# A change to a kernel

A Trainium2 kernel in Tile for eight cores. Each change is traced through the code before it is run; then its result is given, and at the end why.

## The inputs

From the reference program:

~~~python
kernel_name = 'mk_audio_tower_d1_tok_audfeat768_r4_543824'
~~~

The reference program's inputs, by name, type and shape, before any split over the cores:

~~~text
x: bfloat16 [4, 750, 192]
L0_tok_w: bfloat16 [192, 1]
L0_tok_b: bfloat16 [1]
L0_attn_w_qkv: bfloat16 [576, 192]
L0_attn_b_qkv: bfloat16 [576]
L0_attn_w_proj: bfloat16 [192, 192]
L0_attn_b_proj: bfloat16 [192]
L0_ffn_norm1_w: bfloat16 [192]
L0_ffn_w_qkv: bfloat16 [192, 1152]
L0_ffn_w_out: bfloat16 [768, 192]
L0_ffn_norm2_w: bfloat16 [192]
L0_ffn_w_router: bfloat16 [192, 16]
L0_ffn_w_gate_up: bfloat16 [16, 192, 768]
L0_ffn_w_down: bfloat16 [16, 384, 192]
~~~

## The kernel

This version passes the check below. Parts that the changes do not touch are left out, as marked.

~~~python
import numpy as np
import concourse.bass as bass
from concourse.replica_groups import get_hbm_peer
from concourse import mybir
F32 = mybir.dt.float32
F32R = mybir.dt.float32r
F16 = mybir.dt.float16
BF = mybir.dt.bfloat16
U32 = mybir.dt.uint32
AF = mybir.ActivationFunctionType
OP = mybir.AluOpType
AX = mybir.AxisListType
NT = 525
NQ = 263
NQP = 264
TPT = 125
NJ = 6
BIG = -1e30
def input_shard_spec():
    return {"x": (("core_a", "core_b"), None, None)}
def _bf(a):
    import ml_dtypes
    return np.asarray(a, dtype=np.float32).astype(ml_dtypes.bfloat16)
def _positions(half):
    own = [2 * i + half for i in range(262)] + [524]
    oth = [2 * i + 1 - half for i in range(262)]
    return np.array(own[:256] + oth[:256] + own[256:] + oth[256:])
def _tables():
# ... lines 29 to 31 left out
    T = {}
# ... lines 33 to 115 left out
    G = {}
    sel = np.zeros((64, 128), np.float32)
    selp = np.zeros((64, 256), np.float32)
# ... lines 119 to 134 left out
    qsc = np.ones((128, 6), np.float32)
    sc4 = np.ones((128, 3), np.float32)
    nlo = np.zeros((128, 2), np.float32)
# ... lines 138 to 145 left out
        for hf in range(2):
# ... lines 147 to 152 left out
    wpm = np.ones((128, 1), np.float32)
# ... lines 154 to 175 left out
    v4 = np.zeros((128, 128), np.float32)
# ... lines 177 to 180 left out
def kernel(tc, ins, outs):
# ... lines 182 to 187 left out
    V, S, PE, GP = nc.vector, nc.scalar, nc.tensor, nc.gpsimd
    with tc.sbuf_pool(name="cst", bufs=1) as cp, tc.sbuf_pool(name="wk", bufs=2) as wk, \
            tc.psum_pool(name="ps", bufs=1) as pp:
        ph1 = tc.sbuf_pool(name="ph1", bufs=1)
        p1 = ph1.__enter__()
        def psA(shape, dt=F32, name="psA"):
            return pp.tile(shape, dt, name=name, tag="A", bufs=2)
        def psS(shape, dt=F32, name="psS"):
            t = pp.tile([128, 1024], dt, name=name, tag="S", bufs=2)
            if len(shape) == 2:
                return t[:, 0:shape[1]]
            return t[:, 0:shape[1] * shape[2]].rearrange("p (a b) -> p a b", a=shape[1])
        def psC(shape, dt=F32, name="psC"):
            if dt == F32 and len(shape) == 2 and shape[0] == 128:
                return pp.tile([128, 512], dt, name=name, tag="C", bufs=2)[:, 0:shape[1]]
            return pp.tile(shape, dt, name=name, tag="C", bufs=2)
        def warm(t, n):
            for _ in range(n):
                PE.matmul(t[:, 264:512], eyeb, gb[:, 0:248], start=False, stop=True, skip_group_check=True)
        psB = psA
        ph0 = tc.sbuf_pool(name="ph0", bufs=1)
        p0 = ph0.__enter__()
        S.preload_act_table_set("natural_log_exp_and_others")
        xt = p1.tile([TPT, NJ, 192], BF, name="xt")
        nc.sync.dma_start(out=xt[:], in_=ins["x"][0].rearrange("(t p) c -> p t c", p=TPT))
        wtok = p1.tile([TPT, 192], BF, name="wtok")
        nc.scalar.dma_start(out=wtok[:], in_=ins["L0_tok_w"][:, :].rearrange("c o -> o c").to_broadcast([TPT, 192]))
        btok = p1.tile([TPT, 1], BF, name="btok")
        nc.scalar.dma_start(out=btok[:], in_=ins["L0_tok_b"][:].unsqueeze(0).to_broadcast([TPT, 1]))
        gf = cp.tile([128, G["f32"].shape[1]], F32, name="gf")
# ... lines 218 to 220 left out
        qsc = gf[:, o:o + 6]; o += 6
        sc4 = gf[:, o:o + 3]; o += 3
        nlo = gf[:, o:o + 2]; o += 2
        kbm = gf[:, o:o + 8].rearrange("p (h j) -> p h j", h=2); o += 8
        m4 = gf[:, o:o + 4]; o += 4
        wpm = gf[:, o:o + 1]; o += 1
# ... lines 227 to 229 left out
        gb = cp.tile([128, G["bf"].shape[1]], BF, name="gb")
        nc.scalar.dma_start(out=gb[:], in_=gd["bf"][:, :])
        eyeb, selb, selp = gb[:, 0:128], gb[0:64, 128:256], gb[0:64, 256:512]
# ... lines 233 to 235 left out
        gh = cp.tile([128, 128], F16, name="gh")
        nc.sync.dma_start(out=gh[:], in_=gd["f16"][:, :])
        eyeh = gh[:, 0:128]
        def tload(k, shape, dt):
            t = p0.tile(shape, dt, name="t_" + k) if k == "posrow" else (cp if k in ("cs", "mask", "mask_s2") else p1).tile(shape, dt, name="t_" + k)
            src = td[k]
            if len(shape) == 2:
                nc.sync.dma_start(out=t[:], in_=src[bass.ds(pid, 1), :, :].rearrange("o p f -> (o p) f"))
            else:
                nc.sync.dma_start(out=t[:], in_=src[bass.ds(pid, 1), :, :, :].rearrange("o p a f -> (o p) a f"))
            return t
        posrow = tload("posrow", [128, NT], F16)
        wq = p0.tile([64, 9, 256], BF, name="wq")
        nc.scalar.dma_start(out=wq[:, :, 0:192], in_=ins["L0_attn_w_qkv"][:, :].rearrange("(t p) c -> p t c", p=64))
        rowt = p1.tile([128, 1046], F16, name="rowt")
# ... lines 251 to 254 left out
        bq = p1.tile([64, 9], BF, name="bq")
# ... lines 256 to 259 left out
        v4in = p1.tile([128, 128], F32, name="v4in")
        nc.sync.dma_start(out=v4in[:], in_=gd["v4ones"][:, :])
        wpn = p1.tile([96, 2, 192], BF, name="wpn")
        nc.sync.dma_start(out=wpn[:], in_=ins["L0_attn_w_proj"][:, :].rearrange("(t p) c -> p t c", p=96))
        vaug = [p1.tile([128, 3, 640], F32R, name=f"vaug{t}") for t in range(4)]
        wqk2 = p1.tile([128, 3, 1152], BF, name="wqk2")
# ... lines 266 to 270 left out
        bpr = cp.tile([1, 192], BF, name="bpr")
        nc.sync.dma_start(out=bpr[:], in_=ins["L0_attn_b_proj"][:].unsqueeze(0))
        n1b = cp.tile([128, 192], BF, name="n1b")
        nc.sync.dma_start(out=n1b[:], in_=ins["L0_ffn_norm1_w"][:].unsqueeze(0).to_broadcast([128, 192]))
        n2b = cp.tile([128, 192], BF, name="n2b")
# ... lines 276 to 280 left out
        wo = cp.tile([128, 12, 192], BF, name="wo")
# ... lines 282 to 284 left out
        wr = cp.tile([128, 2, 16], BF, name="wr")
# ... lines 286 to 288 left out
        wga = cp.tile([128, 16, 768], BF, name="wga")
# ... lines 290 to 292 left out
        zf = cp.tile([128, 128], F32, name="zf")
        V.memset(zf[:], 0.0)
        prod = p0.tile([128, 1152], F32, name="prod")
        junk = cp.tile([128, 512], BF, name="junk")
        jb = p0.tile([128, 768], BF, name="jb")
        V.tensor_tensor(prod[:TPT].rearrange("p (t c) -> p t c", t=NJ), xt[:], wtok[:].unsqueeze(1).to_broadcast([TPT, NJ, 192]), OP.mult)
        s1 = p0.tile([TPT, 72], F32, name="s1")
        V.tensor_reduce(s1[:], prod[:TPT].rearrange("p (a b) -> p a b", b=16), AX.X, OP.add)
        sc = p1.tile([TPT, NJ], F32, name="sc")
        V.tensor_reduce(sc[:], s1[:].rearrange("p (a b) -> p a b", b=12), AX.X, OP.add)
        V.tensor_scalar(sc[:], sc[:], btok[:], None, OP.add)
        srow = p0.tile([TPT, 750], F32, name="srow")
        for hh in range(2):
            pt = psA([TPT, 375])
            for t3 in range(3):
                t = hh * 3 + t3
                PE.transpose(pt[:, t3 * TPT:(t3 + 1) * TPT], sc[:, t:t + 1].to_broadcast([TPT, TPT]), eye[0:TPT, 0:TPT])
            S.copy(srow[:, hh * 375:(hh + 1) * 375], pt[:])
        st = p1.tile([TPT, NJ, 6], F32, name="st")
        mv = p1.tile([TPT, NJ, 2], F32, name="mv")
        rstd = p1.tile([TPT, NJ], F32, name="rstd")
        for t in range(NJ):
            V.bn_stats(st[:, t], xt[:, t])
        for t in range(NJ):
            V.bn_aggr(mv[:, t], st[:, t])
        epst = cp.tile([128, 3], F32, name="epst")
        GP.memset(epst[:, 2:3], 1e-5 * 1e-6)
        GP.memset(epst[:, 0:1], 1e-5)
        GP.memset(epst[:, 1:2], 1e-6)
        S.activation(rstd[:], mv[:, :, 1], AF.Ln, bias=epst[0:TPT, 0:1])
        S.activation(rstd[:], rstd[:], AF.Exp, scale=-0.5)
        nmr = p1.tile([TPT, NJ], F32, name="nmr")
        GP.tensor_tensor(nmr[:], mv[:, :, 0], rstd[:], OP.mult)
        GP.tensor_scalar(nmr[:], nmr[:], -1.0, None, OP.mult)
        af = p0.tile([TPT, NJ, 192], F32, name="af")
        ahl = p0.tile([TPT, NJ, 384], F16, name="ahl")
        for t in range(NJ):
            S.activation(af[:, t], xt[:, t], AF.Identity, scale=rstd[:, t:t + 1], bias=nmr[:, t:t + 1])
            GP.tensor_copy(ahl[:, t, 0:192], af[:, t])
            GP.tensor_tensor(ahl[:, t, 192:384], af[:, t], ahl[:, t, 0:192], OP.subtract)
        rk = p1.tile([TPT, 3, NJ], F32, name="rk")
        V.memset(rk[:], 0.0)
        for t in range(NJ):
            if t:
                V.tensor_scalar(jb[:TPT, 0:TPT * t], srow[:, 0:TPT * t], sc[:, t:t + 1], 0.0, OP.is_ge, OP.add, accum_out=rk[:, 0, t:t + 1])
            V.tensor_scalar(jb[:TPT, TPT * t:750], srow[:, TPT * t:750], sc[:, t:t + 1], 0.0, OP.is_gt, OP.add, accum_out=rk[:, 1, t:t + 1])
            V.scalar_tensor_tensor(junk[:TPT, 0:TPT], srow[:, TPT * t:TPT * (t + 1)], sc[:, t:t + 1], lt[0:TPT, 0:TPT], OP.is_equal, OP.mult, accum_out=rk[:, 2, t:t + 1])
        rank = p1.tile([TPT, NJ], F32, name="rank")
        V.tensor_tensor(rank[:], rk[:, 0], rk[:, 1], OP.add)
        V.tensor_tensor(rank[:], rank[:], rk[:, 2], OP.add)
        P = p1.tile([TPT, NJ, NT], BF, name="P")
        for t in range(NJ):
            V.tensor_scalar(P[:, t], posrow[0:TPT], rank[:, t:t + 1], None, OP.is_equal)
        V.tensor_copy(wq[:, :, 192:256], wq[:, :, 0:64])
        bqc = p1.tile([128, 9], F32, name="bqc")
        pt = psA([128, 9])
        PE.matmul(pt[:], selb, bq[:], start=True, stop=True)
        V.tensor_copy(bqc[:], pt[:])
        bqq = p1.tile([128, 6], F32, name="bqq")
        pt = psA([128, 6])
        for hf in range(2):
            PE.matmul(pt[:, 3 * hf:3 * hf + 3], selp[:, 128 * hf:128 * hf + 128], bq[:, 0:3], start=True, stop=True)
        V.tensor_tensor(bqq[:], pt[:].rearrange("p (h g) -> p g h", h=2), qsc.rearrange("p (g h) -> p g h", g=3), OP.mult)
        wqt = p1.tile([128, 6, 3, 256], BF, name="wqt")
        for t in range(6):
            pt = psS([128, 3, 256])
            for m in range(3):
                PE.matmul(pt[:, m, :], wq[:, t, 64 * (m == 2) + 128 * (m == 1):64 * (m == 2) + 128 * (m == 1) + 128], selp, start=True, stop=True)
            S.copy(wqt[:, t], pt[:])
        wvt = p1.tile([128, 3, 192], BF, name="wvt")
        for m in range(3):
            pt = psA([128, 192])
            for t in range(3):
                PE.matmul(pt[:, 64 * t:64 * t + 64], wq[:, 6 + t, 64 * (m == 2) + 128 * (m == 1):64 * (m == 2) + 128 * (m == 1) + 128], eyeb[0:64, 0:64], start=True, stop=True)
            S.copy(wvt[:, m], pt[:])
        wpa = p1.tile([128, 3, 192], BF, name="wpa")
        wpd = p0.tile([96, 2, 3, 4, 2, 16], BF, name="wpd")
        for r in range(2):
            S.copy(wpd[:, :, :, :, r, :], wpn[:].rearrange("p t (g j d) -> p t g j d", g=3, j=4))
        for g in range(3):
            pt = psA([128, 192])
            for t in range(2):
                PE.matmul(pt[:, 96 * t:96 * t + 96], wpd[:, t, g].rearrange("p j r d -> p (j r d)"), eyeb[0:96, 0:96], start=True, stop=True)
            V.tensor_scalar(wpa[:, g], pt[:], wpm, None, OP.mult)
        onec = cp.tile([128, 128], F32, name="onec")
        GP.memset(onec[:], 1.0)
        for t in range(4):
            GP.memset(vaug[t][:].bitcast(F32), 0.0)
            GP.tensor_copy(vaug[t][:].rearrange("p g (j f) -> p (g j) f", j=4)[:, :, 31], onec[:, 0:12])
        v4 = p1.tile([128, 3, 4, 32], F32R, name="v4")
        for g in range(3):
            GP.tensor_copy(v4[:, g], v4in[:].rearrange("p (j f) -> p j f", j=4))
        wqd = cp.tile([128, 3, 15, 160], BF, name="wqd")
        def build_wqd(h0, h1):
            n = h1 - h0
            for k in range(3):
                w4 = wqk2[:, k, 64 * h0:64 * h1].rearrange("p (h a two) -> p h a two", two=2, a=32)
                for par, blocks in ((0, 3), (1, 2)):
                    dst = wqd[:, k, h0:h1, :].rearrange("p h (b a) -> p h b a", b=5)[:, :, par::2, :]
                    S.copy(dst, w4[:, :, :, par].unsqueeze(2).to_broadcast([128, n, blocks, 32]))
        aT = p1.tile([128, 3, NT], F16, name="aT")
        for m in range(3):
            pt = psA([128, 512])
            for t in range(NJ):
                PE.matmul(pt[:], ahl[:, t, m * 128:(m + 1) * 128], P[:, t, 0:512], start=(t == 0), stop=(t == NJ - 1))
            S.copy(aT[:, m, 0:512], pt[:])
        pt = psA([128, 3, 16])
        for m in range(3):
            for t in range(NJ):
                PE.matmul(pt[:, m, 0:13], ahl[:, t, m * 128:(m + 1) * 128], P[:, t, 512:525], start=(t == 0), stop=(t == NJ - 1))
        V.tensor_copy(aT[:, :, 512:525], pt[:, :, 0:13])
        aT4 = p1.tile([128, 3, 4, 32], F16, name="aT4")
        GP.memset(aT4[:], 0.0)
        for j in range(4):
            V.tensor_copy(aT4[:, :, j, 0:13], pt[:, :, 0:13])
# ... lines 408 to 410 left out
        QSTa = p1b.tile([128, 6, 288], F32R, name="QSTa")
        QST = [QSTa[:, p, 0:NQP] for p in range(6)]
        QM = [p1b.tile([128, NQP], F32R, name=f"QM{p}") for p in range(6)]
        KSTa = p1b.tile([128, 6, 544], F32R, name="KSTa")
        KST = [KSTa[:, p] for p in range(6)]
        KB = [p1b.tile([128, 4, 32], F32R, name=f"KB{p}") for p in range(6)]
        QB1 = [p1b.tile([128, 4, 32], F32R, name=f"QB1{p}") for p in range(6)]
        Ma = p1b.tile([128, 12, 128], BF, name="Ma")
        GP.tensor_copy(KSTa[:, :, 525:544], zf[:, 0:19].unsqueeze(1).to_broadcast([128, 6, 19]))
        GP.tensor_copy(QSTa[:, :, 263:288], zf[:, 0:25].unsqueeze(1).to_broadcast([128, 6, 25]))
        V.memset(Ma[:], 0.0)
        def qkv(p):
            g, hf = p // 2, p % 2
            ws = slice(128 * hf, 128 * hf + 128)
            pq = psC([128, NQP])
            for m in range(3):
                PE.matmul(pq[:, 0:256], wqt[:, g, m, ws], aT[:, m, 0:256], start=(m == 0), stop=False, skip_group_check=True)
            PE.matmul(pq[:, 0:256], exs[:, 0], eqr[:, 0:256], start=False, stop=True, skip_group_check=True)
            for m in range(3):
                PE.matmul(pq[:, 256:263], wqt[:, g, m, ws], aT[:, m, 512:519], start=(m == 0), stop=False, skip_group_check=True)
            PE.matmul(pq[:, 256:263], exs[:, 0], eqr[:, 256:263], start=False, stop=True, skip_group_check=True)
            tq = wk.tile([128, NQP], F32, name="tq")
            S.activation(tq[:, 0:263], pq[:, 0:263], AF.Identity, scale=qsc[:, p:p + 1], bias=bqq[:, p:p + 1])
            V.tensor_copy(QST[p][:, 0:263], tq[:, 0:263])
            V.scalar_tensor_tensor(QST[p][:, 0:263], QST[p][:, 0:263].bitcast(F32), nlo[:, 0:1], tq[:, 0:263], OP.mult, OP.add)
            GP.tensor_tensor(QB1[p][:], QSTa[:, p, 256:288].bitcast(F32).unsqueeze(1).to_broadcast([128, 4, 32]),
                             kbm[:, hf].unsqueeze(2).to_broadcast([128, 4, 32]), OP.mult)
            pk = psS([128, 528])
            for c0, cn in ((0, 512), (512, 13)):
                for m in range(3):
                    PE.matmul(pk[:, c0:c0 + cn], wqt[:, 3 + g, m, ws], aT[:, m, c0:c0 + cn], start=(m == 0), stop=False)
                PE.matmul(pk[:, c0:c0 + cn], exs[:, 1], ekr[:, c0:c0 + cn], start=False, stop=True)
            S.copy(KST[p][:, 0:525], pk[:, 0:525])
            V.scalar_tensor_tensor(KST[p][:, 0:525], KST[p][:, 0:525].bitcast(F32), nlo[:, 1:2], pk[:, 0:525], OP.mult, OP.add)
            GP.tensor_tensor(KB[p][:], KST[p][:, 512:544].bitcast(F32).unsqueeze(1).to_broadcast([128, 4, 32]),
                             kbm[:, hf].unsqueeze(2).to_broadcast([128, 4, 32]), OP.mult)
        def vproj1(t):
            pv = psA([128, 192])
            for m in range(3):
                PE.matmul(pv[:], aT[:, m, t * 128:(t + 1) * 128], wvt[:, m], start=(m == 0), stop=(m == 2))
            va = vaug[t][:].rearrange("p g (j f) -> p g j f", j=4)
            pv4 = pv[:].rearrange("p (g j d) -> p g j d", g=3, j=4)
            S.copy(va[:, :, :, 0:16], pv4)
            V.tensor_tensor(va[:, :, :, 16:31], pv4[:, :, :, 0:15], va[:, :, :, 0:15].bitcast(F32), OP.subtract)
        def vtail():
            pv = psA([128, 192])
            for m in range(3):
                PE.matmul(pv[:], aT4[:, m].rearrange("p a b -> p (a b)"), wvt[:, m], start=(m == 0), stop=(m == 2))
            pv4 = pv[:].rearrange("p (g j d) -> p g j d", g=3, j=4)
            v4t = wk.tile([128, 3, 4, 16], F32, name="v4t", bufs=1)
            for g in range(3):
                V.tensor_tensor(v4t[:, g], pv4[:, g], m4.unsqueeze(2).to_broadcast([128, 4, 16]), OP.mult)
                V.tensor_copy(v4[:, g, :, 0:16], v4t[:, g])
                V.tensor_tensor(v4[:, g, :, 16:31], v4t[:, g, :, 0:15], v4[:, g, :, 0:15].bitcast(F32), OP.subtract)
        qrange = [(0, 128), (128, 263), (0, 128), (128, 263)]
        coff = [0, 128, 263, 391]
# ... lines 467 to 470 left out
        def s_steps(g):
            mx = [None, None]
            def head(qt):
                def f():
                    p4 = psA([128, 4, 14])
                    for hf in range(2):
                        PE.matmul(p4[:].rearrange("p a b -> p (a b)"), QST[2 * g + hf][:, qt * 128:(qt + 1) * 128],
                                  KB[2 * g + hf][:, :, 0:14], start=(hf == 0), stop=(hf == 1))
                    mx[qt] = wk.tile([128, 4], F32, name="mx", bufs=4)
                    V.tensor_reduce(mx[qt][:], p4[:, :, 0:13], AX.X, OP.max)
                return f
            def main(p, qt):
                def f():
                    M = mxs[p][qt]
                    ps = [psA([128, 512]) for a in range(2)]
                    for a in range(2):
                        rs = slice(64 * a, 64 * a + 64)
                        PE.matmul(ps[a][:], QST[p][rs, qt * 128:(qt + 1) * 128], KST[p][rs, 0:512], start=True, stop=True)
                    for a in range(2):
                        j = 2 * (p % 2) + a
                        V.tensor_tensor_reduce(junk[:, 0:512], ps[a][:], corr_s[:, qt], 1.0, mx[qt][:, j:j + 1], OP.add, OP.max, M[:, 64 * a + 18:64 * a + 19])
                return f
            def q2():
                mx2 = wk.tile([128, 2], F32, name="mx2")
                ps = psA([128, 512])
                ps2 = psA([128, 16])
                for hf in range(2):
                    PE.matmul(ps[:], QB1[2 * g + hf][:].rearrange("p a b -> p (a b)"), KST[2 * g + hf][:, 0:512], start=(hf == 0), stop=(hf == 1))
                for hf in range(2):
                    PE.matmul(ps2[:, 0:14], QB1[2 * g + hf][:].rearrange("p a b -> p (a b)"), KST[2 * g + hf][:, 512:526], start=(hf == 0), stop=(hf == 1))
                V.tensor_tensor_reduce(junk[:, 0:512], ps[:], corr_s2[:, 0:512], 1.0, -3e38, OP.add, OP.max, mx2[:, 0:1])
                V.tensor_tensor_reduce(junk[:, 0:13], ps2[:, 0:13], corr_s2[:, 512:525], 1.0, mx2[:, 0:1], OP.add, OP.max, mx2[:, 1:2])
                mx2s[g] = mx2
            def qm():
                mx2 = mx2s[g]
                for hf in range(2):
                    p = 2 * g + hf
                    L2 = wk.tile([128, 128], BF, name="L2")
                    V.tensor_scalar(L2[:], selm[:, hf], mx2[:, 1:2], None, OP.mult)
                    pm = psA([128, NQP])
                    for qt in range(2):
                        PE.matmul(pm[:, 128 * qt:128 * qt + 128], mxs[p][qt], neyeb, start=True, stop=True)
                    PE.matmul(pm[:, 256:264], L2[:], r7, start=True, stop=True)
                    V.tensor_tensor(QM[p][:], QST[p].bitcast(F32), pm[:], OP.add)
            st = [head(0)] + [main(2 * g + h, 0) for h in range(2)] + [head(1), q2] + [main(2 * g + h, 1) for h in range(2)] + [qm]
            return st
        pos_ = {}
        def st_unit(p, tp, step):
            g = p // 2
            Ps = []
            ps = [psS([128, 2, 512]) for a in range(2)]
            for k in range(2):
                t = tp + 2 * k
                for a in range(2):
                    rs = slice(64 * a, 64 * a + 64)
                    PE.matmul(ps[a][:, k, 0:NQP], KST[p][rs, t * 128:(t + 1) * 128], QM[p][rs, :], start=True, stop=False, skip_group_check=True)
            if step is not None:
                step()
            for a in range(2):
                for k in range(2):
                    t = tp + 2 * k
                    q0, q1 = qrange[t]
                    PE.matmul(ps[a][:, k, q0:q1], eyeh, corr_t[:, coff[t]:coff[t] + q1 - q0], start=False, stop=True, skip_group_check=True)
                Pt = wk.tile([128, 2, NQP], F32R, name="Pt2", bufs=3)
                S.activation(Pt[:], ps[a][:, :, 0:NQP], AF.Exp, scale=float(slope[2 * p + a]))
                Ps.append(Pt)
            def pv():
                if g not in pos_:
                    pos_[g] = psC([128, 512])
                po = pos_[g][:, 0:NQP]
                for a in range(2):
                    j = 2 * (p % 2) + a
                    for k in range(2):
                        PE.matmul(po[:], vaug[tp + 2 * k][:, g, 128 * j:128 * (j + 1)], Ps[a][:, k], start=(p % 2 == 0 and tp == 0 and a == 0 and k == 0), stop=False)
                warm(pos_[g], 2)
            return pv
        def st_t4(g, step):
            if step is not None:
                step()
            ps = psS([128, NQP])
            for hf in range(2):
                PE.matmul(ps[:], KB[2 * g + hf][:].rearrange("p a b -> p (a b)"), QM[2 * g + hf][:], start=(hf == 0), stop=False, skip_group_check=True)
            PE.matmul(ps[:, 256:264], eyeh, corr_t4[:], start=False, stop=True, skip_group_check=True)
            Pt = wk.tile([128, 2, NQP], F32R, name="Pt2", bufs=3)
            S.activation(Pt[:, 0], ps[:], AF.Exp, scale=sc4[:, g:g + 1])
            def pv():
                po = pos_[g][:, 0:NQP]
                PE.matmul(po[:], v4[:, g].rearrange("p j f -> p (j f)"), Pt[:, 0], start=False, stop=True)
                Os = wk.tile([128, NQP], F32, name="Os")
                V.tensor_copy(Os[:], po[:])
                pb = psC([128, NQP])
                PE.matmul(pb[:], bcl, Os[:], start=True, stop=True)
                rl = wk.tile([128, NQP], F32, name="rl")
                S.activation(rl[:], pb[:], AF.Ln)
                S.activation(rl[:], rl[:], AF.Exp, scale=-1.0)
                Xo = wk.tile([128, NQP], F32, name="Xo")
                GP.tensor_tensor(Xo[:], Os[:], rl[:], OP.mult)
                X1 = wk.tile([128, NQP], F16, name="X1", bufs=3)
                V.tensor_scalar(X1[:], Xo[:], bqc[:, 6 + g:7 + g], None, OP.add)
                X2 = wk.tile([128, NQP], F16, name="X2", bufs=3)
                V.scalar_tensor_tensor(X2[:], Xo[:], bqc[:, 6 + g:7 + g], X1[:], OP.add, OP.subtract)
                X1s[g], X2s[g] = X1, X2
            return pv
        def interleave(units, steps, lag, pend):
            n = 0
            for i, u in enumerate(units):
                pend.append(u(steps[n] if n < len(steps) else None))
                n += 1
                while n < min(len(steps), 2 * (i + 1)):
                    steps[n]()
                    n += 1
                while len(pend) > lag:
                    pend.pop(0)()
        qkv(0)
        qkv(1)
        s0 = s_steps(0)
        order = [s0[0], lambda: qkv(2), s0[1], s0[2], lambda: qkv(3), s0[3], s0[4], lambda: vproj1(0), lambda: vproj1(1),
                 s0[5], lambda: qkv(4), s0[6], lambda: vproj1(2), lambda: vproj1(3), s0[7], vtail, lambda: qkv(5)]
        for f in order:
            f()
        KBt = [cp.tile([128, 528], F32R, name=f"KBt{g}") for g in range(3)]
        onesr = cp.tile([128, 128], F32R, name="onesr")
        GP.tensor_copy(onesr[:], onec[:, 0:128])
        for g in range(3):
            GP.tensor_copy(KBt[g][64:128, :], zf[64:128, 0:1].to_broadcast([64, 528]))
            GP.tensor_copy(KBt[g][64:65, :], onec[64:65, 0:1].to_broadcast([1, 528]))
            GP.tensor_copy(KBt[g][0:64, 525:528], zf[0:64, 0:3])
        wv2 = cp.tile([128, 3, 192], BF, name="wv2")
        GP.tensor_copy(wv2[:], wqk2[:, :, 960:1152])
        build_wqd(0, 4)
        build_wqd(12, 15)
        build_wqd(4, 8)
        build_wqd(8, 12)
        pend = []
        for g in range(3):
            us = [lambda step, p=2 * g + h, tp=tp: st_unit(p, tp, step) for h in range(2) for tp in range(2)] + [lambda step, g=g: st_t4(g, step)]
            interleave(us, s_steps(g + 1) if g < 2 else [], 1, pend)
        for f in pend:
            f()
        ones1 = cp.tile([1, 128], BF, name="ones1")
        GP.memset(ones1[:], 1.0)
        qts = [(0, 128, 0), (128, 128, 128), (256, 7, 512)]
        n1T = cp.tile([128, 3, NQP], F16, name="n1T")
        GP.memset(n1T[:, :, 263:264], 0.0)
        h2 = cp.tile([128, 3, 192], F32, name="h2")
        a2 = cp.tile([128, 3, 192], F32, name="a2")
        mv2 = wk.tile([128, 3, 2], F32, name="mv2", bufs=1)
# ... lines 618 to 620 left out
        for i, (q0, nq, pc) in enumerate(qts):
            ph = psS([128, 192]) if i < 2 else psA([128, 192])
            phs.append(ph)
            for t in range(NJ):
                PE.matmul(ph[0:nq], P[:, t, pc:pc + nq], xt[:, t], start=(t == 0), stop=False)
            PE.matmul(ph[0:nq], ones1[:, 0:nq], bpr[:], start=False, stop=False)
            for g in range(3):
                PE.matmul(ph[0:nq], X1s[g][:, q0:q0 + nq], wpa[:, g], start=False, stop=False)
                PE.matmul(ph[0:nq], X2s[g][:, q0:q0 + nq], wpa[:, g], start=False, stop=(g == 2))
            S.copy(h2[0:nq, i], ph[0:nq])
            st2 = wk.tile([128, 6], F32, name="st2")
            V.bn_stats(st2[0:nq], ph[0:nq])
            V.bn_aggr(mv2[0:nq, i], st2[0:nq])
        sm = wk.tile([128, 4, 3], F32, name="smln")
        S.activation(sm[:, 0], mv2[:, :, 1], AF.Ln, scale=1.0 + 1e-6, bias=epst[:, 2:3])
        S.activation(sm[:, 1], sm[:, 0], AF.Exp, scale=-0.5)
        nf = wk.tile([128, 3, 192], F32, name="nf", bufs=1)
        nh = wk.tile([128, 3, 384], F16, name="nh", bufs=1)
# ... lines 639 to 654 left out
        wgb = pw.tile([128, 8, 768], BF, name="wgb")
        wd = pw.tile([128, 16, 576], BF, name="wd")
        s16t = pw.tile([128, 16, 128], F16, name="s16t")
        every = cp.tile([128, 3, NQP], F16, name="every")
# ... lines 659 to 667 left out
        KA = [p2.tile([128, 528], F32R, name=f"KA{g}") for g in range(3)]
        V2 = [p2.tile([128, 3, 128], F32R, name=f"V2_{t}") for t in range(5)]
        QAg = {}
        QBb = [p2.tile([128, 4, NQP], F32R, name=f"QB{k}") for k in range(2)]
# ... lines 672 to 675 left out
        def qalloc(g):
            QAg[g] = p2.tile([128, 4, NQP], F32R, name="QA", bufs=2)
# ... lines 678 to 681 left out
        nt = p2.tile([128, 3, 16], F16, name="nt")
# ... lines 683 to 686 left out
        def dup(h, m, k):
            return wqd[:, m, h, 32 * k:32 * k + 128]
        def proj_rope(h, rhs, n, cos, sin, add):
# ... lines 690 to 695 left out
            ta = p2.tile([128, 272], F32, name="ta", bufs=2)
            tb = p2.tile([128, 272], F32, name="tb", bufs=2)
# ... lines 698 to 701 left out
        def kproj(g, piece):
            n = (264, 262)[piece]
            rhs = (n1T, every)[piece]
            cs_ = (csq, cso)[piece]
            ta = proj_rope(12 + g, rhs[:, :, 0:n], n, cs_[:, 0, 0:n], cs_[:, 1, 0:n], V)
            for c0, t0, w in (((0, 0, 256), (512, 256, 7)), ((256, 0, 256), (519, 256, 6)))[piece]:
                S.copy(KA[g][:, c0:c0 + w], ta[:, t0:t0 + w])
                GP.tensor_copy(KBt[g][0:64, c0:c0 + w], KA[g][0:64, c0:c0 + w].bitcast(F32))
                V.tensor_tensor(KA[g][64:128, c0:c0 + w], ta[64:128, t0:t0 + w], KA[g][64:128, c0:c0 + w].bitcast(F32), OP.subtract)
        def vproj(t):
            nk = 128 if t < 4 else 13
            src_ = (n1T[:, :, t * 128:t * 128 + 128] if t < 2 else
                    every[:, :, (t - 2) * 128:(t - 2) * 128 + 128] if t < 4 else nt[:, :, 0:13])
            pv = psA([128, 192])
            for m in range(3):
                PE.matmul(pv[0:nk], src_[:, m], wv2[:, m], start=(m == 0), stop=(m == 2))
            pv3 = pv[0:nk].rearrange("p (g d) -> p g d", g=3)
            S.copy(V2[t][0:nk, :, 0:64], pv3)
            V.tensor_tensor(V2[t][0:nk, :, 64:128], pv3, V2[t][0:nk, :, 0:64].bitcast(F32), OP.subtract)
        def qproj(h, use_pool):
            if h % 4 == 0:
                qalloc(h // 4)
            QA, QB = QAg[h // 4][:, h % 4], QBg[h // 4][:, h % 4]
            ta = proj_rope(h, n1T, NQP, csq[:, 0], csq[:, 1], GP if use_pool else V)
            S.copy(QA, ta[:, 0:NQP])
            (GP if use_pool else V).tensor_tensor(QB[0:64], ta[0:64, 0:NQP], QA[0:64].bitcast(F32), OP.subtract)
        def s2_steps(g):
            mm = p2.tile([128, 2, 4], BF, name="mm", bufs=2)
            def smax(hh):
                def f():
                    h = 4 * g + hh
                    for qt in range(2):
                        ps = psA([128, 512])
                        nk = 256 if qt == 0 else 512
                        for kk in range(1 if qt == 0 else 2):
                            PE.matmul(ps[:, 256 * kk:256 * kk + 256], QAg[g][:, h % 4, qt * 128:(qt + 1) * 128],
                                      KA[g][:, 0:512].rearrange("p (a b c) -> p a b c", a=2, b=2)[:, :, kk, :], start=True, stop=True)
                        V.tensor_tensor_reduce(junk[:, 0:nk], ps[:, 0:nk], mask_s[:, 512 - nk:512], 1.0, -3e38, OP.add, OP.max, mm[:, qt, hh:hh + 1])
                return f
            def q2():
                m28 = p2.tile([28, 2], F32, name="m28", bufs=2)
                m28b = p2.tile([28, 1], BF, name="m28b", bufs=2)
                q28 = p2.tile([128, 28], F32R, name="q28", bufs=2)
                V.tensor_copy(q28[:].rearrange("p (a b) -> p a b", a=4), QAg[g][:, :, 256:263].bitcast(F32))
                ps = psA([128, 512])
                PE.matmul(ps[0:28], q28[:], KA[g][:, 0:512], start=True, stop=True)
                V.tensor_reduce(m28[:, 0:1], ps[0:28], AX.X, OP.max)
                ps = psA([128, 16])
                PE.matmul(ps[0:28, 0:14], q28[:], KA[g][:, 512:526], start=True, stop=True)
                V.tensor_tensor_reduce(junk[0:28, 0:14], ps[0:28, 0:14], mask_s2[:], 1.0, m28[:, 0:1], OP.add, OP.max, m28b[:, 0:1])
                return m28b
            def fin_():
                m28b = q2()
                for qt in range(2):
                    pmr = psA([128, 512])
                    for hh in range(4):
                        PE.matmul(pmr[64:65, hh * 128:(hh + 1) * 128], mm[:, qt, hh:hh + 1], neyeb, start=True, stop=True)
                    S.copy(QBg[g][64:65, :, qt * 128:(qt + 1) * 128], pmr[64:65, :].rearrange("p (a b) -> p a b", a=4))
                pmr2 = psA([128, 32])
                PE.matmul(pmr2[64:65, 0:28], m28b[:], neyeb[0:28, 0:28], start=True, stop=True)
                S.copy(QBg[g][64:65, :, 256:263], pmr2[64:65, 0:28].rearrange("p (a b) -> p a b", a=4))
            return [smax(hh) for hh in range(4)] + [fin_]
        X12 = [None] * 12
        def qk2(out_, g, h, t, q0, nk=128, first=True):
            PE.matmul(out_, KA[g][:, t * 128:t * 128 + nk], QAg[g][:, h % 4, q0:NQP], start=first, stop=False, skip_group_check=True)
            PE.matmul(out_, KBt[g][:, t * 128:t * 128 + nk], QBg[g][:, h % 4, q0:NQP], start=False, stop=False, skip_group_check=True)
        def unit_a(h):
            g = h // 4
            ps = psS([128, 2, 512])
            for k in range(2):
                qk2(ps[:, k, 0:NQP], g, h, 2 * k, 0)
            for k in range(2):
                PE.matmul(ps[:, k, 0:128], eyeb, mask_t[:, 128 * k:128 * k + 128], start=False, stop=True, skip_group_check=True)
            Pa = p2.tile([128, 2, NQP], F32R, name="Pa", bufs=2)
            S.activation(Pa[:], ps[:, :, 0:NQP], AF.Exp, scale=0.125)
            return Pa
        def unit_b(h):
# ... lines 779 to 786 left out
            Pb = p2.tile([128, 2, 136], F32R, name="Pb", bufs=2)
            P4 = p2.tile([13, 8], F32R, name="P4", bufs=2)
# ... lines 789 to 791 left out
        def pv2(h, Pa, psb, Pb, P4):
# ... lines 793 to 797 left out
                def st(t, nk=128):
                    return V2[t][0:nk, g] if w is None else w[0:nk]
# ... lines 800 to 805 left out
            rl = p2.tile([128, NQP], F32, name="rl2", bufs=3)
            S.activation(rl[:], pl, AF.Ln)
            S.activation(rl[:], rl[:], AF.Exp, scale=-1.0)
            Y = p2.tile([64, NQP], F32, name="Y", bufs=3)
# ... lines 810 to 813 left out
        def normed(h, Z, rl):
            GP.tensor_tensor(Z[:], Z[:], rl[0:64], OP.mult)
            X = p2.tile([128, NQP], F16, name="X12", bufs=12)
            V.tensor_copy(X[0:64], Z[:])
            GP.tensor_tensor(X[64:128], Z[:], X[0:64], OP.subtract)
            X12[h] = X
# ... lines 820 to 862 left out
        xT = cp.tile([128, 2, NQP], F16, name="xT")
        xlT = cp.tile([128, 2, NQP], F16, name="xlT")
        GP.memset(xT[:], 0.0)
        xz = cp.tile([128, 2, NQP], F16, name="xz")
        GP.memset(xz[:], 0.0)
        cT = cp.tile([128, NQP], F16, name="cT")
        GP.memset(cT[:], 0.0)
        h3 = p2.tile([128, 3, 192], F32, name="h3")
        res = cp.tile([128, 3, 192], F32, name="res")
        ss = p2.tile([128, 4, 3], F32, name="ss")
        GP.memset(ss[:], 1.0)
        lg = p2.tile([128, 3, 16], F32, name="lg")
        GP.memset(lg[:], 0.0)
        mf = p2.tile([128, 3, 192], F32, name="mf")
        mh = p2.tile([128, 3, 512], F16, name="mh")
# ... lines 878 to 907 left out
        m8 = p2.tile([128, 3, 8], F32, name="m8")
        i8 = p2.tile([128, 3, 8], U32, name="i8")
        for i in range(3):
            V.max(m8[:, i], lg[:, i])
        fi = p2.tile([128, 3, 8], F32, name="fi")
# ... lines 913 to 920 left out
        c1 = p2.tile([128, 3, 16], F32, name="c1")
        c2 = p2.tile([128, 3, 16], F32, name="c2")
        i3 = iota16.unsqueeze(1).to_broadcast([128, 3, 16])
        def bc3(k):
            return fi[:, :, k:k + 1].to_broadcast([128, 3, 16])
# ... lines 926 to 929 left out
        cb = p2.tile([128, 3, 16], F16, name="cb")
# ... lines 931 to 939 left out
        facc_ = pp.tile([128, 1024], F32, name="facc", tag="S", bufs=2)
# ... lines 941 to 943 left out
        hst = [p3.tile([128, 3, 384], F16, name=f"hs{k}") for k in range(2)]
        for k in range(2):
            GP.memset(hst[k][:, :, NQP:384], 0.0)
        def xprep(e):
            cbp = psA([128, NQP])[:]
            PE.matmul(cbp, s16t[:, e], cT[:], start=True, stop=True, skip_group_check=True)
            cb_ = p3.tile([128, NQP], F16, name="cbs", bufs=2)
            S.copy(cb_[:], cbp)
            xe = p3.tile([128, 2, NQP], F16, name="xe", bufs=3)
            GP.tensor_tensor(xe[:, 0], xT[:, 0], cb_[:], OP.mult)
            GP.tensor_tensor(xe[:, 1], xz[:, e % 2], cb_[:], OP.mult)
            return xe
        def gate_up(e, xe):
# ... lines 957 to 959 left out
            for f in range(3):
# ... lines 961 to 969 left out
                sg = p3.tile([128, NQP], F16, name="sg", bufs=3)
# ... lines 971 to 973 left out
        def down(e, hs):
            for i, (q0, nq, pc) in enumerate(qts):
                for f in range(3):
                    PE.matmul(facc[i], hs[:, f, q0:q0 + 128], wd[:, e, 192 * f:192 * (f + 1)],
                              start=(e == 0 and f == 0 and i != 1), stop=(e == 15 and f == 2), skip_group_check=True)
# ... lines 979 to 988 left out
        fin = p3.tile([128, 3, 192], BF, name="fin")
# ... lines 990 to 992 left out
        allo = p3.tile([128, 8, 576], BF, name="allo")
# ... lines 994 to 1011 left out
~~~

## The check

Each version is built for the chip and then run in the instruction-level simulator with its race detector on. The run must end, and the outputs must be finite and agree with the reference within bounds. A version can fail by a data race, a semaphore race, a deadlock, NaN or inf, wrong values, a read of memory that it has not written, or a refusal by the build. The simulator fills memory that was never written with NaN and refuses most reads of bytes that still belong to an earlier tile. Tile gives a tile its slot at its first write; tiles of one tag take their slots in the order in which the code first writes them, while other ready work may be reordered; a deadlock over slots is found when the kernel is built.

## Change 1, to the kernel above

~~~diff
--- before.py
+++ after.py
@@ -319,17 +319,6 @@
         GP.memset(epst[:, 2:3], 1e-5 * 1e-6)
         GP.memset(epst[:, 0:1], 1e-5)
         GP.memset(epst[:, 1:2], 1e-6)
-        S.activation(rstd[:], mv[:, :, 1], AF.Ln, bias=epst[0:TPT, 0:1])
-        S.activation(rstd[:], rstd[:], AF.Exp, scale=-0.5)
-        nmr = p1.tile([TPT, NJ], F32, name="nmr")
-        GP.tensor_tensor(nmr[:], mv[:, :, 0], rstd[:], OP.mult)
-        GP.tensor_scalar(nmr[:], nmr[:], -1.0, None, OP.mult)
-        af = p0.tile([TPT, NJ, 192], F32, name="af")
-        ahl = p0.tile([TPT, NJ, 384], F16, name="ahl")
-        for t in range(NJ):
-            S.activation(af[:, t], xt[:, t], AF.Identity, scale=rstd[:, t:t + 1], bias=nmr[:, t:t + 1])
-            GP.tensor_copy(ahl[:, t, 0:192], af[:, t])
-            GP.tensor_tensor(ahl[:, t, 192:384], af[:, t], ahl[:, t, 0:192], OP.subtract)
         rk = p1.tile([TPT, 3, NJ], F32, name="rk")
         V.memset(rk[:], 0.0)
         for t in range(NJ):
@@ -343,28 +332,79 @@
         P = p1.tile([TPT, NJ, NT], BF, name="P")
         for t in range(NJ):
             V.tensor_scalar(P[:, t], posrow[0:TPT], rank[:, t:t + 1], None, OP.is_equal)
-        V.tensor_copy(wq[:, :, 192:256], wq[:, :, 0:64])
-        bqc = p1.tile([128, 9], F32, name="bqc")
-        pt = psA([128, 9])
-        PE.matmul(pt[:], selb, bq[:], start=True, stop=True)
-        V.tensor_copy(bqc[:], pt[:])
-        bqq = p1.tile([128, 6], F32, name="bqq")
-        pt = psA([128, 6])
-        for hf in range(2):
-            PE.matmul(pt[:, 3 * hf:3 * hf + 3], selp[:, 128 * hf:128 * hf + 128], bq[:, 0:3], start=True, stop=True)
-        V.tensor_tensor(bqq[:], pt[:].rearrange("p (h g) -> p g h", h=2), qsc.rearrange("p (g h) -> p g h", g=3), OP.mult)
-        wqt = p1.tile([128, 6, 3, 256], BF, name="wqt")
-        for t in range(6):
-            pt = psS([128, 3, 256])
+        with tc.manual_schedule(engines={mybir.EngineType.PE, mybir.EngineType.Activation, mybir.EngineType.Pool}):
+            V.tensor_copy(wq[:, :, 192:256], wq[:, :, 0:64])
+            bqc = p1.tile([128, 9], F32, name="bqc")
+            pt = psA([128, 9])
+            PE.matmul(pt[:], selb, bq[:], start=True, stop=True)
+            V.tensor_copy(bqc[:], pt[:])
+            bqq = p1.tile([128, 6], F32, name="bqq")
+            pt = psA([128, 6])
+            for hf in range(2):
+                PE.matmul(pt[:, 3 * hf:3 * hf + 3], selp[:, 128 * hf:128 * hf + 128], bq[:, 0:3], start=True, stop=True)
+            V.tensor_tensor(bqq[:], pt[:].rearrange("p (h g) -> p g h", h=2), qsc.rearrange("p (g h) -> p g h", g=3), OP.mult)
+            wqt = p1.tile([128, 6, 3, 256], BF, name="wqt")
+            pw_ = psC([128, 512])
+            PE.matmul(pw_[:], eyeb, gb[:, 0:512], start=True, stop=True)
+            def wq_prep(t):
+                pt = psS([128, 3, 256])
+                for m in range(3):
+                    PE.matmul(pt[:, m, :], wq[:, t, 64 * (m == 2) + 128 * (m == 1):64 * (m == 2) + 128 * (m == 1) + 128], selp, start=True, stop=True)
+                S.copy(wqt[:, t], pt[:])
+                warm(pw_, 3)
+            wq_prep(0)
+            wq_prep(1)
+            S.activation(rstd[:], mv[:, :, 1], AF.Ln, bias=epst[0:TPT, 0:1])
+            S.activation(rstd[:], rstd[:], AF.Exp, scale=-0.5)
+            nmr = p1.tile([TPT, NJ], F32, name="nmr")
+            GP.scalar_tensor_tensor(nmr[:], mv[:, :, 0], -1.0, rstd[:], OP.mult, OP.mult)
+            af = p0.tile([TPT, NJ, 192], F32, name="af")
+            ahl = p0.tile([TPT, NJ, 384], F16, name="ahl")
+            for t in range(NJ):
+                S.activation(af[:, t], xt[:, t], AF.Identity, scale=rstd[:, t:t + 1], bias=nmr[:, t:t + 1])
+                GP.tensor_copy(ahl[:, t, 0:192], af[:, t])
+                GP.tensor_tensor(ahl[:, t, 192:384], af[:, t], ahl[:, t, 0:192], OP.subtract)
+            for t in range(2, 6):
+                wq_prep(t)
+            wvt = p1.tile([128, 3, 192], BF, name="wvt")
             for m in range(3):
-                PE.matmul(pt[:, m, :], wq[:, t, 64 * (m == 2) + 128 * (m == 1):64 * (m == 2) + 128 * (m == 1) + 128], selp, start=True, stop=True)
-            S.copy(wqt[:, t], pt[:])
-        wvt = p1.tile([128, 3, 192], BF, name="wvt")
-        for m in range(3):
-            pt = psA([128, 192])
-            for t in range(3):
-                PE.matmul(pt[:, 64 * t:64 * t + 64], wq[:, 6 + t, 64 * (m == 2) + 128 * (m == 1):64 * (m == 2) + 128 * (m == 1) + 128], eyeb[0:64, 0:64], start=True, stop=True)
-            S.copy(wvt[:, m], pt[:])
+                pt = psA([128, 192])
+                for t in range(3):
+                    PE.matmul(pt[:, 64 * t:64 * t + 64], wq[:, 6 + t, 64 * (m == 2) + 128 * (m == 1):64 * (m == 2) + 128 * (m == 1) + 128], eyeb[0:64, 0:64], start=True, stop=True)
+                S.copy(wvt[:, m], pt[:])
+            warm(pw_, 8)
+            onec = cp.tile([128, 128], F32, name="onec")
+            GP.memset(onec[:], 1.0)
+            for t in range(4):
+                GP.memset(vaug[t][:].bitcast(F32), 0.0)
+                GP.tensor_copy(vaug[t][:].rearrange("p g (j f) -> p (g j) f", j=4)[:, :, 31], onec[:, 0:12])
+            v4 = p1.tile([128, 3, 4, 32], F32R, name="v4")
+            for g in range(3):
+                GP.tensor_copy(v4[:, g], v4in[:].rearrange("p (j f) -> p j f", j=4))
+            wqd = cp.tile([128, 3, 15, 160], BF, name="wqd")
+            def build_wqd(h0, h1):
+                n = h1 - h0
+                for k in range(3):
+                    w4 = wqk2[:, k, 64 * h0:64 * h1].rearrange("p (h a two) -> p h a two", two=2, a=32)
+                    for par, blocks in ((0, 3), (1, 2)):
+                        dst = wqd[:, k, h0:h1, :].rearrange("p h (b a) -> p h b a", b=5)[:, :, par::2, :]
+                        S.copy(dst, w4[:, :, :, par].unsqueeze(2).to_broadcast([128, n, blocks, 32]))
+            build_wqd(0, 4)
+            aT = p1.tile([128, 3, NT], F16, name="aT")
+            for m in range(3):
+                pt = psA([128, 512])
+                for t in range(NJ):
+                    PE.matmul(pt[:], ahl[:, t, m * 128:(m + 1) * 128], P[:, t, 0:512], start=(t == 0), stop=(t == NJ - 1))
+                S.copy(aT[:, m, 0:512], pt[:])
+            pt = psA([128, 3, 16])
+            for m in range(3):
+                for t in range(NJ):
+                    PE.matmul(pt[:, m, 0:13], ahl[:, t, m * 128:(m + 1) * 128], P[:, t, 512:525], start=(t == 0), stop=(t == NJ - 1))
+            V.tensor_copy(aT[:, :, 512:525], pt[:, :, 0:13])
+            aT4 = p1.tile([128, 3, 4, 32], F16, name="aT4")
+            GP.memset(aT4[:], 0.0)
+            for j in range(4):
+                V.tensor_copy(aT4[:, :, j, 0:13], pt[:, :, 0:13])
         wpa = p1.tile([128, 3, 192], BF, name="wpa")
         wpd = p0.tile([96, 2, 3, 4, 2, 16], BF, name="wpd")
         for r in range(2):
@@ -374,37 +414,6 @@
             for t in range(2):
                 PE.matmul(pt[:, 96 * t:96 * t + 96], wpd[:, t, g].rearrange("p j r d -> p (j r d)"), eyeb[0:96, 0:96], start=True, stop=True)
             V.tensor_scalar(wpa[:, g], pt[:], wpm, None, OP.mult)
-        onec = cp.tile([128, 128], F32, name="onec")
-        GP.memset(onec[:], 1.0)
-        for t in range(4):
-            GP.memset(vaug[t][:].bitcast(F32), 0.0)
-            GP.tensor_copy(vaug[t][:].rearrange("p g (j f) -> p (g j) f", j=4)[:, :, 31], onec[:, 0:12])
-        v4 = p1.tile([128, 3, 4, 32], F32R, name="v4")
-        for g in range(3):
-            GP.tensor_copy(v4[:, g], v4in[:].rearrange("p (j f) -> p j f", j=4))
-        wqd = cp.tile([128, 3, 15, 160], BF, name="wqd")
-        def build_wqd(h0, h1):
-            n = h1 - h0
-            for k in range(3):
-                w4 = wqk2[:, k, 64 * h0:64 * h1].rearrange("p (h a two) -> p h a two", two=2, a=32)
-                for par, blocks in ((0, 3), (1, 2)):
-                    dst = wqd[:, k, h0:h1, :].rearrange("p h (b a) -> p h b a", b=5)[:, :, par::2, :]
-                    S.copy(dst, w4[:, :, :, par].unsqueeze(2).to_broadcast([128, n, blocks, 32]))
-        aT = p1.tile([128, 3, NT], F16, name="aT")
-        for m in range(3):
-            pt = psA([128, 512])
-            for t in range(NJ):
-                PE.matmul(pt[:], ahl[:, t, m * 128:(m + 1) * 128], P[:, t, 0:512], start=(t == 0), stop=(t == NJ - 1))
-            S.copy(aT[:, m, 0:512], pt[:])
-        pt = psA([128, 3, 16])
-        for m in range(3):
-            for t in range(NJ):
-                PE.matmul(pt[:, m, 0:13], ahl[:, t, m * 128:(m + 1) * 128], P[:, t, 512:525], start=(t == 0), stop=(t == NJ - 1))
-        V.tensor_copy(aT[:, :, 512:525], pt[:, :, 0:13])
-        aT4 = p1.tile([128, 3, 4, 32], F16, name="aT4")
-        GP.memset(aT4[:], 0.0)
-        for j in range(4):
-            V.tensor_copy(aT4[:, :, j, 0:13], pt[:, :, 0:13])
         ph0.__exit__(None, None, None)
         phb = tc.sbuf_pool(name="phb", bufs=1, reuse_waits="tile")
         p1b = phb.__enter__()
@@ -597,7 +606,6 @@
             GP.tensor_copy(KBt[g][0:64, 525:528], zf[0:64, 0:3])
         wv2 = cp.tile([128, 3, 192], BF, name="wv2")
         GP.tensor_copy(wv2[:], wqk2[:, :, 960:1152])
-        build_wqd(0, 4)
         build_wqd(12, 15)
         build_wqd(4, 8)
         build_wqd(8, 12)
~~~

### Trace

1. The diff, hunk by hunk.
 - Hunk 1 removes the `rstd` activations, the two Pool operations for `nmr`, and the `af`/`ahl` loop from their place before the ranking. It touches the `p1` tiles `rstd` and `nmr` and the `p0` tiles `af` and `ahl`.
 - Hunk 2 opens `tc.manual_schedule` over PE, Activation and Pool. It holds the weight preparation, the moved normalisation, the new PSUM tile `pw_` (tag C), the `warm(pw_, ...)` calls, the `vaug`/`v4`/`wqd` setup, `build_wqd(0, 4)` and the `aT`/`aT4` code. It turns two Pool instructions into one `GP.scalar_tensor_tensor`.
 - Hunk 3 removes the old copies after `wpa`. The `wpa` code now follows the block.
 - Hunk 4 removes the late `build_wqd(0, 4)`.

2. New operand in the normalisation: `GP.scalar_tensor_tensor(nmr[:], mv[:, :, 0], -1.0, rstd[:], OP.mult, OP.mult)`. The argument order matches the passing use `V.scalar_tensor_tensor(X2[:], Xo[:], bqc[:, 6 + g:7 + g], X1[:], OP.add, OP.subtract)`, which is out, in0, scalar, in1, op0, op1. The result is (mean · -1) · rstd, equal to the old product followed by a factor of -1, because a sign change does not round. The shapes are [125, 6] for all three, and `mv[:, :, 0]` steps 2 elements. All operands are SBUF, so the Trainium skill's rule that GpSimd has no PSUM access (PSUM) is kept. Whether the build accepts this form on Pool is not stated by the Trainium skill; it stays a residual risk of a refusal.

3. Does anything read `rstd`, `nmr`, `af` or `ahl` before the new place? Between the old and new places stand `rk`, `rank` and `P`, which read `srow`, `sc`, `lt` and `posrow` only. The first read of `ahl` is the `aT` matmul with `lhsT=ahl[:, t, m*128:(m+1)*128]`, after the loop over t = 0..5. Each trip writes columns 0:192 by `GP.tensor_copy` and 192:384 by the subtract, so m = 1 (128:256) and m = 2 (256:384) are covered. `epst` column 0 is set by `GP.memset(epst[:, 0:1], 1e-5)` above. The names are bound in time.

4. `pw_` in PSUM. `psC([128, 512])` in F32 returns a whole 2 KiB bank. Tag A takes 2 banks, tag S 2 × 4 KiB = 4 banks, tag C 2 banks: 8 in all, as before. The tile adds no slot. Its first write, `PE.matmul(pw_[:], eyeb, gb[:, 0:512], start=True, stop=True)`, covers all 512 columns, within one bank. `gb` is at least 512 wide, since `selp` is `gb[0:64, 256:512]`, and its DMA fills all 128 partitions.

5. The warm matmuls: `PE.matmul(t[:, 264:512], eyeb, gb[:, 0:248], start=False, stop=True, skip_group_check=True)`. Both widths are 248. They add onto columns 264:512, whose written bits were set by the start matmul in step 4. Count: three after each of six `wq_prep` calls, and eight later, 26 adds of finite constants. No instruction reads `pw_`, so the value cannot reach an output, and no NaN is formed. Every access is by PE. The Trainium skill (TensorE) says that MATMULs start and complete in program order, which orders these accumulations.

6. Could `pw_` block tag C? After `warm(pw_, 8)` it has no further use. The next C tiles are the `pq` tiles of `qkv(0)` and `qkv(1)`, later in the code. `qkv(0)` takes the second slot and `qkv(1)` the first, after the last warm. That warm depends only on earlier matmuls on PE, with no need of a `qkv` result. No circle forms there.

7. Tag S: `wq_prep(0)` and `(1)` take the two slots. `wq_prep(2)` needs slot 0, released by `S.copy(wqt[:, 0], pt[:])`, which stands on Activation before the `rstd` work. `wq_prep(4)` needs the copy of t = 2, which stands after the `af` loop. Each release comes before its taker in code order, the last (t = 5) waiting on the copy of t = 3.

8. Does the fixed order on three engines close a cycle?
 - Activation: copies of `wqt` 0 and 1, Ln, Exp, six `af`, copies 2..5, three `wvt`, six copies per head group in `build_wqd` (3 k × 2 parities), three `aT` copies.
 - Pool: `nmr`, six pairs on `ahl`, `onec`, `vaug`, `v4`, the `aT4` memset.
 - PE: `bqc`, `bqq`, the `pw_` start, preparation and warms, `wvt`, eight warms, `aT`.
 `af` waits for `nmr`; `nmr` waits for Exp, which is earlier on Activation. `aT` on PE waits for `ahl` and `P`; `P` is Vector work resting on `srow`, whose copies and transposes stand before the block. `wq` columns 192:256 are written by Vector before the matmuls. Every wait points to an earlier line, so code order itself is a schedule that runs to the end.

9. Tag A across the block edge. In order: two `pt` tiles of the `srow` transposes, then `bqc`, `bqq`, three of `wvt`, three of `aT`, one [128, 3, 16], then three of `wpa`. Can `bqc` overtake the transposes and hold a slot they need? Tag order follows code order, so `bqc` waits for the first `srow` copy. The [128, 3, 16] tile is released by Vector copies into `aT` and `aT4`; the `aT4` copies wait for the `GP.memset(aT4[:], 0.0)`, which needs nothing from `wpa`. Its `[:, :, 0:13]` columns are all written before they are read.

10. `build_wqd(0, 4)` moved up. It reads `wqk2[:, k, 0:256]` and writes `wqd[:, k, 0:4, :]`. `wqk2` is made before line 266; its load lies in lines 266 to 270, which are left out, but that span precedes both the old and new places, and the code in between printed here writes nothing to it. `wqd` is still filled for heads 0..14: 0–4 here, then 12–15, 4–8, 8–12. `par::2` over 5 blocks gives 3 and 2, matching `blocks`.

11. Memory lifetime. `wpd`, `af`, `ahl` and `wq` belong to `p0`, and all reads of them still stand before `ph0.__exit__`; `wpa` with `wpd` moved only after `aT`. `onec` and `wqd` stay in `cp`, `v4`, `aT` and `aT4` in `p1`. No SBUF tile is added, so the totals hold. `onec` is set before the `vaug` copies, `v4in` is loaded above, and on Pool each copy and memset works on its own partitions, so the cross-core caution of the Trainium skill does not bite.

12. Bindings after the block: `build_wqd`, `v4`, `wqt`, `wvt`, `bqq`, `bqc`, `aT4` are function locals bound in the `with` body and stay bound. The inner `pt` of `wq_prep` is local to it and disturbs no outer `pt`. `pw_` differs from the later pool `pw`.

13. Weighing. Nothing printed yields a race, cycle, bad value or unwritten read. The risks left are build matters: the Pool form of `scalar_tensor_tensor`, and how `manual_schedule` treats neighbours outside it, on which the printed lines are silent. The riskiest new access is the accumulating warm on `pw_`, closed by the full-width start matmul. The forecast is a pass, with a refusal by the build as the next likeliest result and a slot deadlock after it.

Verdict before the run: it passes the check (chance of passing: 77 in 100).

### Result

The version was refused by the build.

~~~text
ValueError: I-275: Engine Pool is invalid for TensorScalarPtr instruction. Must be DVE. A scalar_tensor_tensor runs only on the Vector engine (DVE), and the compiler refuses the program. Use nc.vector.scalar_tensor_tensor
~~~

## Trying a fix

Steps 2 and 13 of the trace named this risk, the Pool form of `scalar_tensor_tensor`. Message I-275 rejects exactly `GP.scalar_tensor_tensor(nmr[:], mv[:, :, 0], -1.0, rstd[:], OP.mult, OP.mult)`: Pool is invalid, DVE is required. The two earlier Pool instructions give the same product; no other printed `scalar_tensor_tensor` runs on `GP`.

~~~diff
--- before.py
+++ after.py
@@ -358,5 +358,6 @@
             S.activation(rstd[:], rstd[:], AF.Exp, scale=-0.5)
             nmr = p1.tile([TPT, NJ], F32, name="nmr")
-            GP.scalar_tensor_tensor(nmr[:], mv[:, :, 0], -1.0, rstd[:], OP.mult, OP.mult)
+            GP.tensor_tensor(nmr[:], mv[:, :, 0], rstd[:], OP.mult)
+            GP.tensor_scalar(nmr[:], nmr[:], -1.0, None, OP.mult)
             af = p0.tile([TPT, NJ, 192], F32, name="af")
             ahl = p0.tile([TPT, NJ, 384], F16, name="ahl")
~~~

Both restored instructions passed on Pool in the kernel before the change, so the refusal goes, and `nmr` stays on Pool inside the scheduled block. They use the same 125 partitions from the same start, so in `nmr` each core reads only what it wrote. No tile is added. A fault that the early refusal hid, such as a slot deadlock around `pw_` or at the edge of `manual_schedule`, remains the main risk. Chance of passing: 82 in 100.

The patched version passed the check.

The run confirms that the refusal is gone, and that the build found no slot deadlock and the detector no race with `pw_`, the warms and `manual_schedule` in place; the patched version was not run on a chip. The patch cures the fault and adds no order beyond what two dependent instructions need. It gives up only the fusion of the `nmr` product into one instruction. No hunk was tested alone.

## Why change 1 failed

The engine that issues an instruction decides whether it may exist at all: by the message, the fused form belongs to the Vector engine alone. Shapes, operand order and memory play no part. Before the change, `nmr` was made on Pool by a multiply and a separate factor of -1.0, two forms that the build accepts there, and the printed fused calls all went through `V`.

On a chip. The build refuses this version, so no program exists and nothing reaches a chip.

The trace in hindsight. Step 2 reached the deciding line and then left its question open. It compared the argument order with `V.scalar_tensor_tensor(X2[:], ...)`, a Vector call, which proves nothing about Pool, and wrote that acceptance on Pool "stays a residual risk". Step 13 ranked the refusal only second to a pass.

Step 3 has two false sentences. Between the old and new places of the normalisation also stand the copy within `wq`, the `bqc`, `bqq` and `pw_` code and `wq_prep(0)` and `wq_prep(1)`, with their reads of `wq`, `bq`, `gb` and `qsc`. The first read of `ahl` is the subtract inside the loop, which follows the copy into columns 0:192. The step's conclusion still holds, because none of the code between reads `rstd`, `nmr`, `af` or `ahl`.

The printed code gave a strong hint. Every `scalar_tensor_tensor` in the printed part of the first passing kernel is issued through `V`, while Pool spent two instructions on `nmr`, and the fused one was the only new Pool operation of the change. That pattern should have raised the forecast of a refusal.

Step 10's "0–4 here, then 12–15, 4–8, 8–12" repeats the half-open arguments of the calls; `build_wqd(0, 4)` fills heads 0 to 3, and the four calls together fill heads 0 to 14, as the step says. The claim of steps 6 to 9 that no cycle forms over slots or engine order agrees with the run: the patched version keeps those lines and passed.

To carry over. When an edit fuses an operation or moves it to another engine, check that this instruction form exists there: `scalar_tensor_tensor` is Vector-only by the message, and a call of the same name through `V` is no evidence for `GP` or any other engine.
